# A change to a kernel

A Trainium2 kernel in raw Bass. Each change is traced through the code before it is run; then its result is given, and at the end why.

## The inputs

From the reference program:

~~~python
kernel_name = 'mk_xattn_ffn_d2_seqx_r2_54a787'
~~~

The reference program's inputs, by name, type and shape:

~~~text
x: float32 [2, 2048, 512]
ctx_1024: float32 [2, 128, 512]
itok_BxS_0_511: int32 [2, 2048]
L0_xattn_Wq: float32 [512, 512]
L0_xattn_Wkv: float32 [1024, 512]
L0_xattn_Wo: float32 [512, 512]
L0_ffn_rhs: float32 [512, 512]
L1_xattn_in_proj_weight: float32 [1536, 512]
L1_xattn_in_proj_bias: float32 [1536]
L1_xattn_out_w: float32 [512, 512]
L1_xattn_out_b: float32 [512]
L1_ffn_w_switch: float32 [512, 8]
L1_ffn_b_switch: float32 [8]
L1_ffn_w1: float32 [8, 512, 2048]
L1_ffn_b1: float32 [8, 2048]
L1_ffn_w2: float32 [8, 2048, 512]
L1_ffn_b2: float32 [8, 512]
~~~

## The kernel

This version passes the check below. Parts that the changes do not touch are left out, as marked.

~~~python
import numpy as np
import concourse.bass as bass
from concourse import mybir
from contextlib import ExitStack
P = 128
B, S, D = 2, 2048, 512
T = B * S
KEYS = 128
H, HD = 16, 32
KC = D // P
HPC = H // KC
SUP = 512
NSUB = SUP // P
NSUP = T // SUP
NSUP_B = NSUP // B
NT = T // P
E, F = 8, 2048
CAP = T // 2 // E
RT = CAP // P
NU, UF = 4, F // 4
UC = UF // P
# ... lines 22 to 29 left out
X_BANK = (0, 1, 0, 1)
NS = 2 * NSUP
RING = 6
def build(nc, x, ctxT, segT, seg, wq0, wkv0, wo0, rhs, wqkv1, bq1, bk1, bv1, wo1, bo1,
# ... lines 34 to 39 left out
    inv_dram = nc.dram_tensor("inv_scratch", [2, HPC, KC * SUP], fp32, kind="Internal").ap()
    x_tiles = x.rearrange("(n p) d -> n p d", p=P)
    x2_tiles = x2_dram.rearrange("(n p) d -> n p d", p=P)
    out_tiles = out.rearrange("(n p) d -> n p d", p=P)
    slot_tiles = slots_dram.rearrange("(n p) d -> n p d", p=P)
    ctx = ExitStack()
    with ctx:
# ... lines 47 to 50 left out
        def sb(name, shape, dt):
            return attn.enter_context(nc.sbuf_tensor(name, shape, dt))
        def sem(name):
            return ctx.enter_context(nc.semaphore(name))
        ident = keep("ident", [P, P], fp32)
# ... lines 56 to 66 stand in the diff
        c_raw = sb("c_raw", [P, RING, SUP], fp32)
        inv = sb("inv", [P, SUP], fp32)
        wo_hi, wo_lo = sb("wo_hi", [P, KC, D], f32r), sb("wo_lo", [P, KC, D], f32r)
        cT_hi = sb("cT_hi", [P, KC, SUP], f32r)
        with nc.sbuf_tensor("c_full", [P, KC, SUP], fp32) as c_full:
            pass
        cT_lo = sb("cT_lo", [P, KC, SUP], f32r)
        xb = sb("xb", [P, NSUB, D], fp32)
        xs0 = sb("xs0", [P, NSUB, ROW], fp32)
        xs1 = sb("xs1", [P, NSUB, ROW], fp32)
        xn = sb("xn", [P, NSUB, D], fp32)
# ... lines 78 to 101 left out
        t_shift = sb("t_shift", [P, NSUB], fp32)
# ... lines 103 to 110 left out
        wsw_sb = sb("wsw_sb", [P, KC, HD], fp32)
        bsw_sb = sb("bsw_sb", [P, 1], fp32)
        pick = sb("pick", [P, E], fp32)
        logits, expl = sb("logits", [P, NSUB, E], fp32), sb("expl", [P, NSUB, E], fp32)
        top8, top_at = sb("top8", [P, NSUB, 8], fp32), sb("top_at", [P, NSUB, 8], u32)
        route, psum_e, pmax, scale_t = (sb("route", [P, NSUB], fp32), sb("psum_e", [P, NSUB], fp32),
                                        sb("pmax", [P, NSUB], fp32), sb("scale_t", [P, NSUB], fp32))
        lane8 = sb("lane8", [P, E], fp32)
        onehot = sb("onehot", [P, NSUB, E], bf16)
        upto, onesb = sb("upto", [P, P], bf16), sb("onesb", [P, P], bf16)
        carry, place = sb("carry", [P, E], fp32), sb("place", [P, NSUB, E], fp32)
        pos, full = sb("pos", [P, NSUB], fp32), sb("full", [P, NSUB], fp32)
        slot_f, slot = sb("slot_f", [P, NSUB], fp32), sb("slot", [P, NSUB], u32)
        token_num = sb("token_num", [P, NT], i32)
        logP = q_sets[:, :, :].rearrange("p a b -> p (a b)").bitcast(fp32)
# ... lines 126 to 128 left out
        wk_stage = (probs[:, :, :], xn[:, :, :])
        wv_stage = (c_raw[:, 0:KC, :], xs0[:, :, 0:D])
        ctxT_sb = xb[:, 0:2, :].rearrange("p a (c n) -> p (a c) n", c=2)
        def flat(a):
# ... lines 133 to 138 stand in the diff
        moe = ExitStack()
        ctx.enter_context(moe)
        def mb(name, shape, dt):
            return moe.enter_context(nc.sbuf_tensor(name, shape, dt))
        NR = NU
# ... lines 144 to 156 left out
        e_var_eps = mb("e_var_eps", [P, RT], fp32)
        e_rstd = mb("e_rstd", [P, RT], fp32)
# ... lines 159 to 166 stand in the diff
                ("ctx", "wk0", "wv0", "wk1", "wv1", "wq0", "wo0", "wq1", "wo1", "rhs", "small", "bv", "bo")}
# ... lines 168 to 176 left out
        xb_load = [sem(f"xb_load{j}") for j in range(NSUB)]
# ... lines 178 to 182 left out
        q_done, q_hi_done, q_lo_done = sem("q_done"), sem("q_hi_done"), sem("q_lo_done")
        r_done, max_done, m_done, aux_done = sem("r_done"), sem("max_done"), sem("m_done"), sem("aux_done")
        st_done, exp_done = sem("st_done"), sem("exp_done")
        pv_done, craw_done, sum_done = sem("pv_done"), sem("craw_done"), sem("sum_done")
        inv_done, inv_store, invb_load = sem("inv_done"), sem("inv_store"), sem("invb_load")
        c_mul, c_hi_done, c_lo_done = sem("c_mul"), sem("c_hi_done"), sem("c_lo_done")
        o_done, res_done, xb_biased = sem("o_done"), sem("res_done"), sem("xb_biased")
# ... lines 190 to 194 left out
        rt_done, rt_evac, r_log, r_log_evac, r_lt, r_lt_evac = (
            sem("rt_done"), sem("rt_evac"), sem("r_log"), sem("r_log_evac"), sem("r_lt"), sem("r_lt_evac"))
# ... lines 197 to 203 stand in the diff
        tokn_load, tok_load, b2_load = sem("tokn_load"), sem("tok_load"), sem("b2_load")
# ... lines 205 to 208 left out
        e_y, e_yb, e_yout, e_id, y_store = sem("e_y"), sem("e_yb"), sem("e_yout"), sem("e_id"), sem("y_store")
# ... lines 210 to 216 stand in the diff
        def batch(s):
            return s % NSUP // NSUP_B
        def ahead(e, u, steps, more):
            if u + steps < NU:
                return e, u + steps
            return (e + 1, u + steps - NU) if more else None
        def mm3(out, a_hi, a_lo, b_hi, b_lo, start, stop):
            nc.tensor.matmul(out, a_hi, b_hi, start=start, stop=False)
            nc.tensor.matmul(out, a_hi, b_lo, start=False, stop=False)
            return nc.tensor.matmul(out, a_lo, b_hi, start=False, stop=stop)
        def wait(e, s, v):
            if not isinstance(v, int) or v > 0:
                e.wait_ge(s, v)
# ... lines 230 to 232 left out
        def cols128(n):
            return slice(n * P, (n + 1) * P)
        def head(g):
            return slice(HD * g, HD * (g + 1))
        def real(s):
            return 0 <= s < NS
        block = ctx.enter_context(nc.Block())
        @block.sync
        def _(sp):
            def load(dst, src, s):
                sp.dma_start(dst, src).then_inc(s, 16)
            def chunked(w):
                return w.rearrange("(k p) n -> p k n", p=P)
            def load_x(s, j, dst, sems):
                if layer(s) == 1:
                    sp.wait_ge(x2_store[j], 16 * (s - NSUP + 1))
                load(dst[:, j, :], (x_tiles, x2_tiles)[layer(s)][NSUB * (s % NSUP) + j, :, :], sems[j])
# ... lines 250 to 275 left out
            def w1_load(e, u):
                load(w1_raw[:, u, :, :], w1_u[e, u, :, :, :], w_load[0][u])
            def w2_load(e, u):
                load(w2_raw[:, u, :, :], w2_u[e, u, :, :, :], w_load[1][u])
            def unit_loads(e, u):
                wait(sp, w_lo_done[0], NU * (e - 1) + u + 1)
                w1_load(e, u)
                wait(sp, w_lo_done[1], NU * (e - 1) + u + 1)
                w2_load(e, u)
            def expert(e, more, units=True):
                for u in range(NU):
                    if units:
                        unit_loads(e, u)
# ... lines 289 to 295 stand in the diff
                        sp.wait_ge(xT_done, NSUB * (X - 1) + j + 1)
                        load_x(X, j, xa, xa_load)
                if 0 < X < NSUP:
                    sp.wait_ge(seg_clamped, X)
                    load_seg(X)
                if i == -1:
                    sp.wait_ge(wq_done, 1)
# ... lines 303 to 313 left out
                if i == 3:
                    sp.wait_ge(rhs_done, KC)
                    load(w_stage, chunked(wqkv1[:, 0:D]), ld_w["wq1"])
                if i == 7:
                    sp.wait_ge(wq_done, 2)
# ... lines 319 to 340 stand in the diff
                        if layer(TT) == 0:
# ... lines 342 to 356 stand in the diff
                expert(e, True)
            expert(E - 1, False)
        @block.gpsimd
        def _(pool):
# ... lines 361 to 401 left out
            def tail_root(s, h):
                inverse_root(t_var_eps[:, 2 * h:2 * h + 2], t_mean_var[:, 2 * h:2 * h + 2, 1],
                             t_rstd[:, 2 * h:2 * h + 2], t_aggr, NSUB * s + 2 * h + 2,
                             t_var, 2 * s + h + 1, t_rstd_done)
# ... lines 406 to 452 left out
            def bias_xb(s, j):
                pool.wait_ge(xb_load[j], 16 * (s + 1))
                if s == NSUP and j == 0:
                    pool.wait_ge(ld_w["bo"], 16)
                g_.tensor_tensor(xb[:, j, :], xb[:, j, :], bo_sb, ALU.add).then_inc(xb_biased, 1)
            def scatter_rows(s):
                wait_apart(pool, r_slot, s - NSUP + 1)
                if s == NSUP:
                    pool.wait_ge(slot_zero, 16 * E * RT)
                for j in range(NSUB):
# ... lines 463 to 469 stand in the diff
                if i == -2:
                    sets(0)
                    continue
                if real(O) and layer(O) == 1:
# ... lines 474 to 490 left out
                if i == 1:
                    pool.wait_ge(rhs_amax, 1)
                    pool.wait_ge(v_evac, 2 * B)
                    g_.partition_all_reduce(rscale[:, :], xn[:, 0, :], P,
                                            bass.bass_isa.ReduceOp.absmax).then_inc(rhs_all, 1)
                if real(O):
                    tail_root(O, 0)
                if 0 <= X < NSUP and X > 0:
# ... lines 499 to 504 stand in the diff
            def scatter(e):
                for r in range(RT):
                    wait_apart(pool, e_yout, RT * e + r + 1)
                    pool.indirect_dma_start(
                        out, bass.IndirectOffsetOnAxis(ap=tok_id[:, r:r + 1], axis=0),
# ... lines 510 to 515 stand in the diff
            scatter(E - 1)
            pool.wait_ge(y_store, 16 * E * RT)
        @block.scalar
        def _(act):
# ... lines 520 to 535 left out
            def exps(s, m):
                for g in range(HPC):
                    act.wait_ge(st_done, HPC * (KC * s + m) + g + 1)
                    if g == 0:
                        wait(act, sum_done, KC * s + m)
                    a.activation(probs[:, g, :], st_bank[g][:, :], ACT.Exp).then_inc(exp_done, 1)
            def q_high(s, m):
                act.wait_ge(q_done, KC * s + m + 1)
                wait(act, st_done, HPC * (KC * (s - 1) + m + 1))
                if layer(s) == 0:
                    a.activation(qT_hi[:, m, :], q_bank[:, :], ACT.Copy).then_inc(q_hi_done, 1)
                else:
                    a.activation(qT_hi[:, m, :], q_bank[:, :], ACT.Identity,
                                 bias=bq_sb[:, m:m + 1]).then_inc(q_hi_done, 1)
# ... lines 550 to 563 stand in the diff
                a.activation(xa[:, j, :], xa[:, j, :], ACT.Identity, bias=shift[:, j:j + 1],
                             scale=rstd[:, j:j + 1]).then_inc(xn_done, 1)
            def x_high(s, j):
                act.wait_ge(xT_done, NSUB * s + j + 1)
                wait(act, q_done, KC * s)
                a.activation(xT_hi[:, :, cols128(j)],
                             st_bank[X_BANK[j]][:, :].rearrange("p (k t) -> p k t", k=KC),
                             ACT.Copy).then_inc(xT_hi_done, 1)
            def aux_copy(s):
                act.wait_ge(m_done, s + 1)
                wait(act, st_done, HPC * KC * s)
                a.activation(aux[:, :], st_bank[3][:, :], ACT.Copy).then_inc(aux_done, 1)
            def tail_norm(s, j):
# ... lines 577 to 587 stand in the diff
                for j in (2 * h, 2 * h + 1):
                    a.activation(xn[:, j, :], xn[:, j, :], ACT.Identity, bias=magic[:, 0:1],
                                 scale=linv[:, j:j + 1]).then_inc(f_q, 1)
                wait(act, f_T, 2 * s + h)
                for j in (2 * h, 2 * h + 1):
                    act.wait_ge(f_q, NSUB * s + j + 1)
                    a.activation(zb[:, j % 2, :], xn[:, j, :], ACT.Identity, bias=magic[:, 1:2]).then_inc(f_z, 1)
            def z_copy(s, h):
                act.wait_ge(f_T, 2 * s + h + 1)
                wait(act, f_acc, NSUB * s + 2 * h)
                a.activation(zT[:, :, :, :].rearrange("p a k t -> p (a k t)"), o_bank[:, :].bitcast(bf16),
                             ACT.Copy).then_inc(f_T_evac, 1)
            def route_copy(s, j):
                act.wait_ge(rt_done, NSUB * (s - NSUP) + j + 1)
# ... lines 602 to 614 stand in the diff
            def wq_high(L):
                act.wait_ge(ld_w[f"wq{L}"], 16)
                wait(act, q_done, KC * NSUP * L)
                a.activation(wq_hi[:, :, :], w_stage, ACT.Copy, scale=SCALE).then_inc(wq_hi_done, 1)
            def wo_high(L):
                act.wait_ge(ld_w[f"wo{L}"], 16)
                wait(act, o_done, NT * L)
                a.activation(wo_hi[:, :, :], w_stage, ACT.Copy).then_inc(wo_hi_done, 1)
# ... lines 623 to 625 left out
            act.wait_ge(bias_scaled, 1)
# ... lines 627 to 633 stand in the diff
                if i > -2:
# ... lines 635 to 703 left out
                if mid:
                    c_copy(i, 3)
                if fr:
                    aux_copy(F)
                if i == NSUP - 2:
# ... lines 709 to 714 stand in the diff
                a.activation(w1_hi[:, u % 2, :, :], w1_raw[:, u, :, :], ACT.Copy).then_inc(w_hi_done[0], 1)
            def w2_high(e, u):
                act.wait_ge(w_load[1][u], 16 * (e + 1))
                wait(act, e_y, NU * e + u - 1)
                a.activation(w2_hi[:, u % 2, :, :], w2_raw[:, u, :, :], ACT.Copy).then_inc(w_hi_done[1], 1)
            def hidden(e, u):
                c = NU * e + u
                wait(act, e_hlo, c - 1)
                for f in range(UC):
                    if f % 2 == 0:
                        act.wait_ge(e_h, RT * c + f // 2 + 1)
                    a.activation(hid[:, u % 2, f, :], hT_bank[u % 2][f // 2][:, CAP * (f % 2):CAP * (f % 2 + 1)], ACT.Relu,
                                 bias=b1_sb[:, bass.ds(c * UC + f, 1)]).then_inc(e_relu, 1)
# ... lines 728 to 730 left out
            def rows_high(e):
                wait(act, e_h, RT * NU * e)
                for r in range(RT):
                    act.wait_ge(e_T, RT * e + r + 1)
                    a.activation(tT_hi[:, :, cols128(r)], tt_bank[r][:, :].rearrange("p (k t) -> p k t", k=KC),
                                 ACT.Copy).then_inc(e_T_hi, 1)
            act.wait_ge(sum_done, KC * NS)
# ... lines 738 to 743 stand in the diff
            w1_high(0, 1)
# ... lines 745 to 762 left out
        def _(dve):
# ... lines 764 to 881 left out
            def inverse(s, h):
                half = slice(SUP // 2 * h, SUP // 2 * (h + 1))
                if h == 0:
                    dve.wait_ge(sum_done, KC * (s + 1))
                    wait(dve, inv_store, 16 * s)
                v.reciprocal(inv[:, half], sum_bank[:, half]).then_inc(inv_done, 1)
            def c_scale(s, m):
                n = KC * s + m
# ... lines 890 to 900 stand in the diff
                if layer(s) == 0:
                    dve.wait_ge(xb_load[j], 16 * (s + 1))
                    wait(dve, x2_store[j], 16 * s)
                    if s == 0:
                        dve.wait_ge(v_done, 2 * B)
                else:
                    dve.wait_ge(xb_biased, NSUB * (s - NSUP) + j + 1)
# ... lines 908 to 914 stand in the diff
                    v.bn_stats(t_moments[:, j, :], xs_of(s)[:, j, 0:D]).then_inc(t_stats, 1)
                for j in (2 * h, 2 * h + 1):
                    wait_apart(dve, t_stats, NSUB * s + j + 1)
                    v.bn_aggr(t_mean_var[:, j, :], t_moments[:, j, :]).then_inc(t_aggr, 1)
            def tail_shift(s, h):
                two = slice(2 * h, 2 * h + 2)
                dve.wait_ge(t_rstd_done, 2 * s + h + 1)
                v.scalar_tensor_tensor(t_shift[:, two], t_mean_var[:, two, 0], -1.0, t_rstd[:, two],
                                       ALU.mult, ALU.mult).then_inc(t_shift_done, 1)
# ... lines 924 to 940 left out
            def link(ins):
                count[0] += 1
                ins.then_inc(r_step, 1)
                dve.wait_ge(r_step, count[0])
            def mark(ins):
                count[0] += 1
                ins.then_inc(r_step, 1)
# ... lines 948 to 954 stand in the diff
                    mark(v.max(top8[:, j, :], logits[:, j, :]))
                dve.wait_ge(r_step, count[0])
                v.tensor_tensor(expl[:, :, :], logits[:, :, :],
                                top8[:, :, 0:1].to_broadcast([P, NSUB, E]), ALU.subtract).then_inc(r_negtop, 1)
                for j in range(NSUB):
                    mark(v.max_index(top_at[:, j, :], top8[:, j, :], logits[:, j, :]))
                dve.wait_ge(r_step, count[0])
                link(v.tensor_copy(route[:, :], top_at[:, :, 0]))
                v.tensor_tensor(onehot[:, :, :], lane8[:, :].unsqueeze(1).to_broadcast([P, NSUB, E]),
                                route[:, :].unsqueeze(2).to_broadcast([P, NSUB, E]), ALU.is_equal)\
                    .then_inc(r_hot, 1)
            def place_tokens(s):
                n = s - NSUP
                dve.wait_ge(r_exp, n + 1)
                link(v.tensor_reduce(psum_e[:, :], expl[:, :, :], AX.X, ALU.add))
                link(v.reciprocal(pmax[:, :], psum_e[:, :]))
# ... lines 971 to 979 stand in the diff
                mark(v.tensor_scalar(full[:, :], pos[:, :], CAP + 0.5, float(NOWHERE), ALU.is_gt, ALU.mult))
                link(v.scalar_tensor_tensor(slot_f[:, :], route[:, :], float(CAP), pos[:, :], ALU.mult, ALU.add))
                link(v.tensor_tensor(slot_f[:, :], slot_f[:, :], full[:, :], ALU.add))
                mark(v.tensor_copy(xs_of(s)[:, :, D + 1], scale_t[:, :]))
                mark(v.tensor_copy(xs_of(s)[:, :, D].bitcast(i32), token_num[:, NSUB * n:NSUB * (n + 1)]))
                wait(dve, slot_store, 16 * NSUB * n)
# ... lines 986 to 992 stand in the diff
            v.tensor_copy(identb[:, :], ident[:, :]).then_inc(dve_consts, 1)
# ... lines 994 to 997 left out
            dve.wait_ge(ld_w["small"], 16 * len(SMALL))
# ... lines 999 to 1005 stand in the diff
                if i > -2:
                    if oo:
                        inverse(O, 0)
# ... lines 1009 to 1096 left out
                if i > -2 and oo:
                    tail_stat(O, 1)
                if i == NSUP - 2:
# ... lines 1100 to 1105 stand in the diff
                                ALU.subtract).then_inc(w_lo_done[0], 1)
            def w2_low(e, u):
                dve.wait_ge(w_hi_done[1], NU * e + u + 1)
# ... lines 1109 to 1130 left out
            def results(e):
# ... lines 1132 to 1135 left out
                for r in range(RT):
                    v.tensor_tensor(y_sb[:, r, :], y_bank[r][:, :], b2_sb[:, :], ALU.add).then_inc(e_yb, 1)
                v.tensor_copy(tok_id[:, :], tok[:, :, D].bitcast(i32)).then_inc(e_id, 1)
                for r in range(RT):
                    dve.wait_ge(e_yb, RT * e + r + 1)
                    v.scalar_tensor_tensor(y_sb[:, r, :], y_sb[:, r, :], tok[:, r, D + 1:D + 2], tok[:, r, 0:D],
# ... lines 1142 to 1147 stand in the diff
            rows_low(0)
            w1_low(0, 1)
# ... lines 1150 to 1171 left out
        def _(pe):
# ... lines 1173 to 1254 left out
            def scores(s, m):
# ... lines 1256 to 1279 left out
                for g in range(HPC):
                    t.matmul(st_bank[g][:, :], kaux[head(g), m, :], aux[head(g), :],
                             start=False, stop=True).then_inc(st_done, 1)
            def weighted(s, m):
                L, b, n = layer(s), batch(s), HPC * (KC * s + m + 1)
# ... lines 1285 to 1300 stand in the diff
                for g in range(HPC):
                    h = HPC * m + g
                    mm = t.matmul(pv_bank[head(g), :], v_sb[:, L, b, HD * h:HD * (h + 1)],
                                  probs[:, g, :], start=True, stop=True, tile_position=(0, HD * g))
                mm.then_inc(pv_done, 1)
                for g in range(HPC):
                    mm = t.matmul(sum_bank[head(g), :], ones_sum[:, m, :], probs[:, g, :],
                                  start=(m == 0), stop=(m == KC - 1), tile_position=(0, HD * g))
                mm.then_inc(sum_done, 1)
            def project_out(s, j):
                if j == 0:
                    pe.wait_ge(wo_done, layer(s) + 1)
                    if s == 0:
# ... lines 1314 to 1326 stand in the diff
                pe.wait_ge(f_z, NSUB * s + 2 * h + 2)
                if h == 0:
                    pe.wait_ge(res_done, NSUB * (s + 1))
# ... lines 1330 to 1332 left out
                for r in range(2):
                    for k in range(KC):
                        mm = t.transpose(bank[:, cols128(KC * r + k)], zb[:, r, cols128(k)], identb[:, :])
                mm.then_inc(f_T, 1)
            def int8_product(s, j):
# ... lines 1338 to 1340 left out
                if j < 2:
                    pe.wait_ge(exp_done, HPC * KC * (s + 2) + j + 1)
                elif j == 2:
                    pe.wait_ge(craw_done, KC * (s + 2) + 1)
                dst = (st_bank[0], st_bank[1], pv_bank, o_bank)[j]
                for k in range(KC):
                    mm = t.matmul(dst[:, :], zT[:, j % 2, k, :], rq[:, k, :], start=(k == 0), stop=(k == KC - 1))
                mm.then_inc(f_acc, 1)
# ... lines 1349 to 1385 stand in the diff
                pe.wait_ge(r_hot, s - NSUP + 1)
# ... lines 1387 to 1400 stand in the diff
                if i > -2:
# ... lines 1402 to 1480 left out
                if mid:
# ... lines 1482 to 1487 stand in the diff
                    wait(pe, e_T_lo, RT * (e - 1) + r + 1)
                    for k in range(KC):
                        mm = t.transpose(tt_bank[r][:, cols128(k)], tokn[:, r, cols128(k)], ident[:, :])
                    mm.then_inc(e_T, 1)
            def hidden(e, u):
# ... lines 1493 to 1497 left out
                for f in range(UC):
                    dst = hT_bank[u % 2][f // 2][:, CAP * (f % 2):CAP * (f % 2 + 1)]
                    for k in range(KC):
                        mm = mm3(dst, w1_hi[:, u % 2, k, cols128(f)], w1_lo[:, u % 2, k, cols128(f)],
# ... lines 1502 to 1539 left out
    bias = np.asarray(L1_xattn_in_proj_bias)
# ... lines 1541 to 1561 left out
~~~

## The check

Each version is built for the chip and then run in the instruction-level simulator with its race detector on. The run must end, and the outputs must be finite and agree with the reference within bounds. A version can fail by a data race, a semaphore race, a deadlock, NaN or inf, wrong values, a read of memory that it has not written, or a refusal by the build. The simulator fills memory that was never written with NaN and refuses most reads of bytes that still belong to an earlier tile. The race detector takes semaphore waits and drains, with what follows from them, as order. Queue order serves between TensorE's matmuls and transposes, except in the row-tile case below; on another engine it does not order a compute instruction's write after an earlier compute instruction's read, whatever the distance. It also counts as data races, when nothing orders them, two engines on one PSUM bank and 32-partition quadrant, reads included; two matmuls from different row tiles of one tiling mode into one bank and quadrant; and two Pool instructions in which different Q7 cores both read or both write the same 16 partitions, the cores being counted from each operand's start partition. A wait on an engine's compute instruction covers its earlier compute instructions. Most reads of SBUF or PSUM bytes last written under another tensor's name are refused, padding included.

## Change 1, to the kernel above

~~~diff
--- before.py
+++ after.py
@@ -56,11 +56,15 @@
         eps_half = keep("eps_half", [P, 8], fp32)
         b1_sb = keep("b1_sb", [P, E * NU * UC], fp32)
         wq_hi, wq_lo = sb("wq_hi", [P, KC, D], f32r), sb("wq_lo", [P, KC, D], f32r)
+        with nc.sbuf_tensor("c_raw_last", [P, KC // 2, SUP], fp32) as c_raw_last:
+            pass
         xT_hi, xT_lo = sb("xT_hi", [P, KC, SUP], f32r), sb("xT_lo", [P, KC, SUP], f32r)
         xa = sb("xa", [P, NSUB, D], fp32)
         k_row = sb("k_row", [P, KC, HPC * KEYS], f32r)
         kT_hi = sb("kT_hi", [P, 2, B, KC, KEYS], f32r)
         kT_lo = sb("kT_lo", [P, 2, B, KC, KEYS], f32r)
+        with nc.sbuf_tensor("c_full_last", [P, KC, SUP], fp32) as c_full_last:
+            pass
         qT_hi, qT_lo = sb("qT_hi", [P, KC, SUP], f32r), sb("qT_lo", [P, KC, SUP], f32r)
         probs = sb("probs", [KEYS, HPC, SUP], fp32)
         v_sb = sb("v_sb", [KEYS, 2, B, D], fp32)
@@ -133,6 +137,15 @@
             return a.rearrange("p a b -> p (a b)").bitcast(fp32).rearrange("p (k t) -> p k t", k=KC)
         xrT = (flat(rq[:, 0:2, :]), flat(rq[:, 2:4, :]), flat(zb[:, :, :]),
                zT[:, :, :, :].rearrange("p a k t -> p (a k t)").bitcast(fp32).rearrange("p (k t) -> p k t", k=KC))
+        LAST = NS - 1
+        def raw_of(s, m):
+            if s == LAST and m >= KC // 2:
+                return c_raw_last[:, m - KC // 2, :]
+            return c_raw[:, (KC * s + m) % RING, :]
+        def c_of(s):
+            return (c_full, cT_hi, cT_lo) if s < LAST else (c_full_last, qT_lo, qT_hi)
+        def xn_of(s):
+            return probs if s == LAST - 1 else xn
         def xs_of(s):
             return xs0 if s < NSUP or (s - NSUP) % 2 else xs1
         attn.close()
@@ -159,8 +172,17 @@
         tok_id = mb("tok_id", [P, RT], u32)
         banks = [ctx.enter_context(nc.psum_tensor(f"bank{i}", [P, 512], fp32)) for i in range(8)]
         st_bank, pv_bank, sum_bank, o_bank, q_bank = banks[0:4], banks[4], banks[5], banks[6], banks[7]
-        counts = pv_bank[:, 2 * NSUB * E:(3 * NSUB + 1) * E]
         hT_bank, y_bank, tt_bank = (banks[0:2], banks[6:8]), banks[2:4], banks[4:6]
+        def out_bank(s, j):
+            return st_bank[0] if s >= LAST - 1 and j % 2 else o_bank
+        def rt_bank(s, j):
+            if s >= LAST - 1:
+                return st_bank[1 + j % 2]
+            return (o_bank, pv_bank if s < LAST - 2 else q_bank)[j % 2]
+        def log_bank(s):
+            return q_bank if s in (LAST - 2, LAST) else pv_bank
+        def counts(s):
+            return log_bank(s)[:, 2 * NSUB * E:(3 * NSUB + 1) * E]
         def r_bank(m, j):
             return (st_bank[j], (st_bank[2], st_bank[3], pv_bank, q_bank)[j])[m == KC - 1]
         ld_w = {n: sem("ld_" + n) for n in
@@ -197,7 +219,7 @@
         r_step, r_negtop, r_exp, r_hot, r_cum, r_place, r_slot, r_plain = (
             sem("r_step"), sem("r_negtop"), sem("r_exp"), sem("r_hot"), sem("r_cum"), sem("r_place"),
             sem("r_slot"), sem("r_plain"))
-        plain_store, slot_store = sem("plain_store"), sem("slot_store")
+        plain_store, plain_late, slot_store = sem("plain_store"), sem("plain_late"), sem("slot_store")
         w_load = [[sem(f"w{n}_load{r}") for r in range(NR)] for n in (1, 2)]
         w_hi_done = [sem(f"w{n}_hi_done") for n in (1, 2)]
         w_lo_done = [sem(f"w{n}_lo_done") for n in (1, 2)]
@@ -210,7 +232,8 @@
         SMALL = [(seg_col[:, :], segT), (bq_sb[:, :], bq1), (bk_sb[:, :], bk1),
                  (wsw_sb[:, :, 0:E], wsw.rearrange("(k p) n -> p k n", p=P)), (bsw_sb[0:E, :], bsw), (b1_sb[:, :], b1)]
         ROUTE_STEPS = 22
-        PLAIN_ALL = 16 * NT
+        PLAIN_ALL = 16 * NSUB * (NSUP - 2)
+        LATE_ALL = 16 * NSUB * 2
         SLOTS_ALL = 16 * NT
         def layer(s):
             return s // NSUP
@@ -289,7 +312,22 @@
                 if more:
                     rows_load(e + 1)
                 result_loads(e)
-            for i in range(-2, NS + 2):
+            def inverse_rows(s):
+                sp.wait_ge(inv_done, 2 * (s + 1))
+                load(inv_dram[s % 2, :, :].rearrange("g (m n) -> (g m) n", m=KC), inv[0:P:8, :], inv_store)
+                sp.wait_ge(inv_store, 16 * (s + 1))
+                if s < LAST:
+                    wait(sp, o_done, NSUB * s)
+                else:
+                    sp.wait_ge(st_done, HPC * KC * NS)
+                for g in range(HPC):
+                    load(c_of(s)[0][head(g), :, :].rearrange("p m n -> p (m n)"),
+                         inv_dram[s % 2, g:g + 1, :].to_broadcast([HD, KC * SUP]), invb_load)
+            def plain_rows(s, j):
+                n = NSUB * (s - NSUP) + j
+                sp.wait_ge(r_plain, n + 1)
+                load(out_tiles[n, :, :], xn_of(s)[:, j, :], plain_store if s < LAST - 1 else plain_late)
+            for i in range(-2, NS - 1):
                 F, X, O, TT = i + 1, i + 2, i - 1, i - 2
                 if X > 0 and real(X):
                     for j in range(NSUB):
@@ -319,22 +357,8 @@
                     load(w_stage, chunked(wo1), ld_w["wo1"])
                     sp.wait_ge(slot_zero, 16 * E * RT)
                     load(bo_sb, bo1.to_broadcast([P, D]), ld_w["bo"])
-                if i == NS - 1:
-                    sp.wait_ge(q_done, KC * NS)
-                    for u in range(NU):
-                        w1_load(0, u)
-                if i == NS:
-                    sp.wait_ge(st_done, HPC * KC * NS)
-                    for u in range(NU):
-                        w2_load(0, u)
                 if real(O):
-                    sp.wait_ge(inv_done, 2 * (O + 1))
-                    load(inv_dram[O % 2, :, :].rearrange("g (m n) -> (g m) n", m=KC), inv[0:P:8, :], inv_store)
-                    sp.wait_ge(inv_store, 16 * (O + 1))
-                    wait(sp, o_done, NSUB * O)
-                    for g in range(HPC):
-                        load(c_full[head(g), :, :].rearrange("p m n -> p (m n)"),
-                             inv_dram[O % 2, g:g + 1, :].to_broadcast([HD, KC * SUP]), invb_load)
+                    inverse_rows(O)
                 if real(TT):
                     for j in range(NSUB):
                         n = NSUB * TT + j
@@ -342,15 +366,36 @@
                             sp.wait_ge(x2_done, n + 1)
                             load(x2_tiles[n, :, :], xs0[:, j, 0:D], x2_store[j])
                         else:
-                            n -= NT
-                            sp.wait_ge(r_plain, n + 1)
-                            load(out_tiles[n, :, :], xn[:, j, :], plain_store)
-                if real(O) and real(O + 1):
+                            plain_rows(TT, j)
+                if real(O):
                     for j in range(NSUB):
                         sp.wait_ge(res_done, NSUB * O + j + 1)
                         load_x(O + 1, j, xb, xb_load)
+            inverse_rows(LAST - 1)
+            inverse_rows(LAST)
+            for j in range(2):
+                sp.wait_ge(res_done, NSUB * (LAST - 1) + j + 1)
+                load_x(LAST, j, xb, xb_load)
+            for j in range(NSUB):
+                plain_rows(LAST - 2, j)
+            for j in range(2, NSUB):
+                sp.wait_ge(res_done, NSUB * (LAST - 1) + j + 1)
+                load_x(LAST, j, xb, xb_load)
+            sp.wait_ge(q_done, KC * NS)
+            for u in range(NU):
+                if u == NU // 2:
+                    sp.wait_ge(c_mul, KC * NS)
+                w1_load(0, u)
+            for j in range(NSUB):
+                plain_rows(LAST - 1, j)
+            sp.wait_ge(st_done, HPC * KC * NS)
+            for u in range(NU):
+                w2_load(0, u)
+            for j in range(NSUB):
+                plain_rows(LAST, j)
             sp.wait_ge(slot_store, SLOTS_ALL)
             sp.wait_ge(plain_store, PLAIN_ALL)
+            sp.wait_ge(plain_late, LATE_ALL)
             rows_load(0)
             expert(0, True, units=False)
             with sp.Fori(1, E - 1) as e:
@@ -463,7 +508,7 @@
                     pool.indirect_dma_start(
                         slots_dram, bass.IndirectOffsetOnAxis(ap=slot[:, j:j + 1], axis=0),
                         xs_of(s)[:, j, :], None, bounds_check=E * CAP - 1, oob_is_err=False).then_inc(slot_store, 16)
-            for i in range(-2, NS + 2):
+            for i in range(-2, NS - 1):
                 F, X, O, TT = i + 1, i + 2, i - 1, i - 2
                 mid = real(i)
                 int8_tail = real(TT) and layer(TT) == 0
@@ -499,6 +544,19 @@
                     sets(X)
                 if real(O):
                     tail_root(O, 1)
+            for j in range(NSUB):
+                bias_xb(LAST - 1, j)
+            scatter_rows(LAST - 2)
+            tail_root(LAST - 1, 0)
+            bias_xb(LAST, 0)
+            bias_xb(LAST, 1)
+            tail_root(LAST - 1, 1)
+            bias_xb(LAST, 2)
+            bias_xb(LAST, 3)
+            tail_root(LAST, 0)
+            tail_root(LAST, 1)
+            scatter_rows(LAST - 1)
+            scatter_rows(LAST)
             def roots(e):
                 inverse_root(e_var_eps[:, :], e_mean_var[:, :, 1], e_rstd[:, :], e_aggr, RT * (e + 1),
                              e_rstd_step, e + 1, e_rstd_done)
@@ -510,6 +568,7 @@
                         y_sb[:, r, :], None, bounds_check=T - 1, oob_is_err=False).then_inc(y_store, 16)
             roots(0)
             pool.wait_ge(plain_store, PLAIN_ALL)
+            pool.wait_ge(plain_late, LATE_ALL)
             with pool.Fori(0, E - 1) as e:
                 roots(e + 1)
                 scatter(e)
@@ -550,14 +609,21 @@
             def c_copy(s, m):
                 n = KC * s + m
                 act.wait_ge(pv_done, n + 1)
-                wait(act, c_mul, n + 1 - RING)
+                if s == LAST and m >= KC // 2:
+                    act.wait_ge(q_done, KC * NS)
+                else:
+                    wait(act, c_mul, n + 1 - RING)
                 if n < RING:
                     act.wait_ge(v_done, B)
-                a.activation(c_raw[:, n % RING, :], pv_bank[:, :], ACT.Copy).then_inc(craw_done, 1)
+                a.activation(raw_of(s, m), pv_bank[:, :], ACT.Copy).then_inc(craw_done, 1)
             def c_high(s, m):
                 act.wait_ge(c_mul, KC * s + m + 1)
-                wait(act, o_done, NSUB * s)
-                a.activation(cT_hi[:, m, :], c_full[:, m, :], ACT.Copy).then_inc(c_hi_done, 1)
+                if s < LAST:
+                    wait(act, o_done, NSUB * s)
+                else:
+                    act.wait_ge(st_done, HPC * KC * NS)
+                full, hi, lo = c_of(s)
+                a.activation(hi[:, m, :], full[:, m, :], ACT.Copy).then_inc(c_hi_done, 1)
             def x_norm(s, j):
                 if j == 0:
                     act.wait_ge(x_shift, s + 1)
@@ -577,11 +643,13 @@
                 act.wait_ge(t_shift_done, 2 * s + j // 2 + 1)
                 if s <= NSUP:
                     wait(act, x2_done, NSUB * (s - 1) + j + 1)
+                elif s == LAST - 1:
+                    act.wait_ge(sum_done, KC * NS)
                 else:
-                    act.wait_ge(plain_store, 16 * NSUB * (s - NSUP))
+                    act.wait_ge(plain_store, 16 * NSUB * min(s - NSUP, NSUP - 2))
                 if s == 0:
                     act.wait_ge(rhs_done, KC)
-                a.activation(xn[:, j, :], xs_of(s)[:, j, 0:D], ACT.Identity, bias=t_shift[:, j:j + 1],
+                a.activation(xn_of(s)[:, j, :], xs_of(s)[:, j, 0:D], ACT.Identity, bias=t_shift[:, j:j + 1],
                              scale=t_rstd[:, j:j + 1]).then_inc(tn_done, 1)
             def quantise(s, h):
                 act.wait_ge(f_linv, 2 * s + h + 1)
@@ -602,13 +670,13 @@
                 if s == NSUP:
                     act.wait_ge(f_acc, NT)
                 wait(act, r_log, s - NSUP)
-                a.activation(xrT[j], (o_bank, pv_bank)[j % 2][:, :].rearrange("p (k t) -> p k t", k=KC), ACT.Copy).then_inc(rt_evac, 1)
+                a.activation(xrT[j], rt_bank(s, j)[:, :].rearrange("p (k t) -> p k t", k=KC), ACT.Copy).then_inc(rt_evac, 1)
             def logits_bias(s):
                 act.wait_ge(r_log, s - NSUP + 1)
                 wait(act, r_lt, s - NSUP)
                 if s == NSUP:
                     act.wait_ge(st_done, HPC * KC * NSUP)
-                a.activation(logP, pv_bank[:, :], ACT.Identity, bias=bsw_sb[:, 0:1]).then_inc(r_log_evac, 1)
+                a.activation(logP, log_bank(s)[:, :], ACT.Identity, bias=bsw_sb[:, 0:1]).then_inc(r_log_evac, 1)
             def choice_exp(s):
                 act.wait_ge(r_negtop, s - NSUP + 1)
                 a.activation(expl[:, :, :], expl[:, :, :], ACT.Exp).then_inc(r_exp, 1)
@@ -627,7 +695,7 @@
             for j in range(NSUB):
                 x_norm(0, j)
             wq_high(0)
-            for i in range(-2, NS + 2):
+            for i in range(-2, NS - 1):
                 F, X, O, TT = i + 1, i + 2, i - 1, i - 2
                 mid, fr, xx, oo, tt = real(i), real(F), real(X), real(O), real(TT)
                 int8_tail, route_tail = tt and layer(TT) == 0, tt and layer(TT) == 1
@@ -709,6 +777,46 @@
                     wq_high(1)
                 if i == NSUP:
                     wo_high(1)
+            route_copy(LAST - 2, 0)
+            route_copy(LAST - 2, 1)
+            exps(LAST, 0)
+            tail_norm(LAST - 2, 2)
+            tail_norm(LAST - 2, 3)
+            c_copy(LAST, 0)
+            exps(LAST, 1)
+            route_copy(LAST - 2, 2)
+            route_copy(LAST - 2, 3)
+            c_copy(LAST, 1)
+            exps(LAST, 2)
+            logits_bias(LAST - 2)
+            c_copy(LAST, 2)
+            exps(LAST, 3)
+            for m in range(KC):
+                c_high(LAST - 1, m)
+            c_copy(LAST, 3)
+            choice_exp(LAST - 2)
+            tail_norm(LAST - 1, 0)
+            tail_norm(LAST - 1, 1)
+            for m in range(KC):
+                c_high(LAST, m)
+            route_copy(LAST - 1, 0)
+            route_copy(LAST - 1, 1)
+            tail_norm(LAST - 1, 2)
+            tail_norm(LAST - 1, 3)
+            route_copy(LAST - 1, 2)
+            route_copy(LAST - 1, 3)
+            logits_bias(LAST - 1)
+            choice_exp(LAST - 1)
+            tail_norm(LAST, 0)
+            tail_norm(LAST, 1)
+            route_copy(LAST, 0)
+            route_copy(LAST, 1)
+            tail_norm(LAST, 2)
+            tail_norm(LAST, 3)
+            route_copy(LAST, 2)
+            route_copy(LAST, 3)
+            logits_bias(LAST)
+            choice_exp(LAST)
             def w1_high(e, u):
                 act.wait_ge(w_load[0][u], 16 * (e + 1))
                 wait(act, e_h, RT * (NU * e + u - 1))
@@ -738,6 +846,7 @@
             act.wait_ge(o_done, NSUB * NS)
             w2_high(0, 0)
             act.wait_ge(plain_store, PLAIN_ALL)
+            act.wait_ge(plain_late, LATE_ALL)
             act.wait_ge(slot_store, 16 * NT)
             w1_high(0, 0)
             rows_high(0)
@@ -890,11 +999,13 @@
                 if m == 0:
                     dve.wait_ge(invb_load, 16 * HPC * (s + 1))
                     dve.wait_ge(craw_done, KC * (s + 1))
-                v.tensor_tensor(c_full[:, m, :], c_raw[:, n % RING, :], c_full[:, m, :],
+                full = c_of(s)[0]
+                v.tensor_tensor(full[:, m, :], raw_of(s, m), full[:, m, :],
                                 ALU.mult).then_inc(c_mul, 1)
             def c_low(s, m):
                 dve.wait_ge(c_hi_done, KC * s + m + 1)
-                v.tensor_tensor(cT_lo[:, m, :], c_full[:, m, :], cT_hi[:, m, :].bitcast(fp32),
+                full, hi, lo = c_of(s)
+                v.tensor_tensor(lo[:, m, :], full[:, m, :], hi[:, m, :].bitcast(fp32),
                                 ALU.subtract).then_inc(c_lo_done, 1)
             def residual(s, j):
                 dve.wait_ge(o_done, NSUB * s + j + 1)
@@ -908,7 +1019,7 @@
                     wait(dve, slot_store, 16 * NSUB * (s - NSUP - 1))
                     if s in (NSUP, NSUP + 1):
                         dve.wait_ge(x2_store[j], 16 * NSUP)
-                v.tensor_tensor(xs_of(s)[:, j, 0:D], o_bank[:, :], xb[:, j, :], ALU.add).then_inc(res_done, 1)
+                v.tensor_tensor(xs_of(s)[:, j, 0:D], out_bank(s, j)[:, :], xb[:, j, :], ALU.add).then_inc(res_done, 1)
             def tail_stat(s, h):
                 for j in (2 * h, 2 * h + 1):
                     dve.wait_ge(res_done, NSUB * s + j + 1)
@@ -948,7 +1059,7 @@
             def choose(s):
                 n = s - NSUP
                 dve.wait_ge(r_lt, n + 1)
-                v.tensor_copy(logits[:, :, :], pv_bank[:, 0:NSUB * E].rearrange("p (j e) -> p j e", e=E))\
+                v.tensor_copy(logits[:, :, :], log_bank(s)[:, 0:NSUB * E].rearrange("p (j e) -> p j e", e=E))\
                     .then_inc(r_lt_evac, 1)
                 wait_apart(dve, r_lt_evac, n + 1)
                 for j in range(NSUB):
@@ -971,9 +1082,9 @@
                 link(v.reciprocal(psum_e[:, :], pmax[:, :]))
                 link(v.tensor_tensor(scale_t[:, :], pmax[:, :], psum_e[:, :], ALU.mult))
                 dve.wait_ge(r_cum, n + 1)
-                link(v.tensor_tensor(place[:, :, :], counts[:, 0:NSUB * E].rearrange("p (j e) -> p j e", e=E),
+                link(v.tensor_tensor(place[:, :, :], counts(s)[:, 0:NSUB * E].rearrange("p (j e) -> p j e", e=E),
                                      carry[:, :].unsqueeze(1).to_broadcast([P, NSUB, E]), ALU.add))
-                link(v.tensor_tensor(carry[:, :], counts[:, NSUB * E:(NSUB + 1) * E], carry[:, :], ALU.add))
+                link(v.tensor_tensor(carry[:, :], counts(s)[:, NSUB * E:(NSUB + 1) * E], carry[:, :], ALU.add))
                 dve.sem_inc(r_place, 1)
                 link(v.tensor_tensor(place[:, :, :], place[:, :, :], onehot[:, :, :], ALU.mult))
                 link(v.tensor_reduce(pos[:, :], place[:, :, :], AX.X, ALU.add))
@@ -986,7 +1097,7 @@
                 v.tensor_scalar(slot[:, :], slot_f[:, :], -1.0, 0.0, ALU.add, ALU.add).then_inc(r_slot, 1)
                 assert count[0] == ROUTE_STEPS * (n + 1)
             def plain(s, j):
-                v.scalar_tensor_tensor(xn[:, j, :], xn[:, j, :], scale_t[:, j:j + 1], xs_of(s)[:, j, 0:D],
+                v.scalar_tensor_tensor(xn_of(s)[:, j, :], xn_of(s)[:, j, :], scale_t[:, j:j + 1], xs_of(s)[:, j, 0:D],
                                        ALU.mult, ALU.add).then_inc(r_plain, 1)
             x_stat(0)
             dve.wait_ge(consts_ready, 2)
@@ -999,7 +1110,7 @@
             v.tensor_scalar(bq_sb[:, :], bq_sb[:, :], SCALE, 0.0, ALU.mult, ALU.add).then_inc(bias_scaled, 1)
             last_key()
             wq_low(0)
-            for i in range(-2, NS + 2):
+            for i in range(-2, NS - 1):
                 F, X, O, TT = i + 1, i + 2, i - 1, i - 2
                 mid, fr, xx, oo, tt = real(i), real(F), real(X), real(O), real(TT)
                 int8_tail, route_tail = tt and layer(TT) == 0, tt and layer(TT) == 1
@@ -1100,6 +1211,47 @@
                     wq_low(1)
                 if i == NSUP:
                     wo_low(1)
+            inverse(LAST - 1, 0)
+            tail_shift(LAST - 2, 1)
+            inverse(LAST - 1, 1)
+            for m in range(KC):
+                c_scale(LAST - 1, m)
+            for m in range(KC):
+                c_low(LAST - 1, m)
+            inverse(LAST, 0)
+            inverse(LAST, 1)
+            residual(LAST - 1, 0)
+            choose(LAST - 2)
+            residual(LAST - 1, 1)
+            place_tokens(LAST - 2)
+            tail_stat(LAST - 1, 0)
+            residual(LAST - 1, 2)
+            tail_shift(LAST - 1, 0)
+            for j in range(NSUB):
+                plain(LAST - 2, j)
+            residual(LAST - 1, 3)
+            tail_stat(LAST - 1, 1)
+            for m in range(KC):
+                c_scale(LAST, m)
+            tail_shift(LAST - 1, 1)
+            for m in range(KC):
+                c_low(LAST, m)
+            residual(LAST, 0)
+            choose(LAST - 1)
+            residual(LAST, 1)
+            tail_stat(LAST, 0)
+            residual(LAST, 2)
+            tail_shift(LAST, 0)
+            residual(LAST, 3)
+            tail_stat(LAST, 1)
+            place_tokens(LAST - 1)
+            tail_shift(LAST, 1)
+            for j in range(NSUB):
+                plain(LAST - 1, j)
+            choose(LAST)
+            place_tokens(LAST)
+            for j in range(NSUB):
+                plain(LAST, j)
             def w1_low(e, u):
                 dve.wait_ge(w_hi_done[0], NU * e + u + 1)
                 v.tensor_tensor(w1_lo[:, u % 2, :, :], w1_raw[:, u, :, :], w1_hi[:, u % 2, :, :].bitcast(fp32),
@@ -1142,6 +1294,7 @@
                                            ALU.mult, ALU.add).then_inc(e_yout, 1)
             w2_low(0, 0)
             dve.wait_ge(plain_store, PLAIN_ALL)
+            dve.wait_ge(plain_late, LATE_ALL)
             dve.wait_ge(slot_store, SLOTS_ALL)
             rows_norm(0)
             w1_low(0, 0)
@@ -1285,16 +1438,16 @@
                 pe.wait_ge(exp_done, n)
                 wait(pe, craw_done, KC * s + m)
                 if m == 0:
-                    if s - 2 >= NSUP:
+                    if NSUP <= s - 2 < LAST - 2:
                         pe.wait_ge(rt_evac, NSUB * (s - 2 - NSUP) + 2)
                     if s == 0:
                         pe.wait_ge(v_evac, B)
                     wait(pe, inv_done, 2 * s)
                 elif m == 1 and 0 <= s - 2 < NSUP:
                     pe.wait_ge(f_deq, NSUB * (s - 2) + 3)
-                elif m == 1 and s - 2 >= NSUP:
+                elif m == 1 and NSUP <= s - 2 < LAST - 2:
                     pe.wait_ge(r_log_evac, s - 2 - NSUP + 1)
-                elif m == 2 and s - 2 >= NSUP:
+                elif m == 2 and NSUP <= s - 2 < LAST - 2:
                     pe.wait_ge(r_place, s - 2 - NSUP + 1)
                 elif m == KC - 1 and real(s + 1):
                     pe.wait_ge(max_done, NSUB * (KC * (s + 1) + 3) + 3)
@@ -1314,13 +1467,14 @@
                         pe.wait_ge(v_evac, 2 * B)
                     if 0 <= s - 1 < NSUP:
                         pe.wait_ge(f_deq, NSUB * s)
-                    elif s > NSUP:
+                    elif NSUP < s < LAST:
                         pe.wait_ge(rt_evac, NSUB * (s - NSUP))
-                wait(pe, res_done, NSUB * s + j)
+                wait(pe, res_done, NSUB * s + j - (s >= LAST - 1 and j > 0))
+                c_hi, c_lo = c_of(s)[1:]
                 for k in range(KC):
                     if j == 0:
                         pe.wait_ge(c_lo_done, KC * s + k + 1)
-                    mm = mm3(o_bank[:, :], cT_hi[:, k, cols128(j)], cT_lo[:, k, cols128(j)],
+                    mm = mm3(out_bank(s, j)[:, :], c_hi[:, k, cols128(j)], c_lo[:, k, cols128(j)],
                              wo_hi[:, k, :], wo_lo[:, k, :], k == 0, k == KC - 1)
                 mm.then_inc(o_done, 1)
             def int8_transpose(s, h):
@@ -1349,37 +1503,44 @@
             def route_transpose(s, j):
                 n = s - NSUP
                 pe.wait_ge(tn_done, NSUB * s + j + 1)
-                if j == 0:
+                if s >= LAST - 1:
+                    pe.wait_ge(rt_evac, NSUB * n + j - 1)
+                elif j == 0:
                     pe.wait_ge(res_done, NSUB * (s + 1))
+                elif j == 1 and s < LAST - 2:
+                    pe.wait_ge(craw_done, KC * (s + 2))
+                    wait(pe, r_place, n)
                 elif j == 1:
-                    pe.wait_ge(craw_done, KC * min(s + 2, NS))
-                    wait(pe, r_place, n)
+                    pe.wait_ge(q_lo_done, KC * NS)
                 elif j == 2:
                     pe.wait_ge(rt_evac, NSUB * n + 1)
                 else:
                     pe.wait_ge(rt_evac, NSUB * n + 2)
-                    if real(s + 2):
+                    if s < LAST - 2:
                         pe.wait_ge(craw_done, KC * (s + 2) + 1)
-                dst = (o_bank, pv_bank)[j % 2]
+                dst = rt_bank(s, j)
                 for k in range(KC):
-                    mm = t.transpose(dst[:, cols128(k)], xn[:, j, cols128(k)], ident[:, :])
+                    mm = t.transpose(dst[:, cols128(k)], xn_of(s)[:, j, cols128(k)], ident[:, :])
                 mm.then_inc(rt_done, 1)
             def route_logits(s):
                 n = s - NSUP
                 pe.wait_ge(consts_ready, 7)
                 pe.wait_ge(rt_evac, NSUB * (n + 1))
+                if s >= LAST - 1:
+                    pe.wait_ge(craw_done, KC * NS)
+                    pe.wait_ge(r_place, n - 1)
                 for j in range(NSUB):
                     for k in range(KC):
-                        mm = t.matmul(pv_bank[head(k), cols128(j)], wsw_sb[:, k, :], xrT[j][:, k, :],
+                        mm = t.matmul(log_bank(s)[head(k), cols128(j)], wsw_sb[:, k, :], xrT[j][:, k, :],
                                       start=True, stop=True, tile_position=(0, HD * k))
                 mm.then_inc(r_log, 1)
             def logits_back(s):
                 n = s - NSUP
                 wait_apart(pe, r_log_evac, n + 1)
-                if real(s + 2):
+                if s < LAST - 2:
                     pe.wait_ge(craw_done, KC * (s + 2) + 2)
                 for j in range(NSUB):
-                    mm = t.matmul(pv_bank[:, E * j:E * (j + 1)], logP[:, cols128(j)], pick[:, :],
+                    mm = t.matmul(log_bank(s)[:, E * j:E * (j + 1)], logP[:, cols128(j)], pick[:, :],
                                   start=True, stop=True)
                 mm.then_inc(r_lt, 1)
             def route_counts(s):
@@ -1387,14 +1548,14 @@
                 for j in range(NSUB + 1):
                     for k in range(min(j, NSUB - 1) + 1):
                         full_tile = k < j
-                        mm = t.matmul(counts[:, E * j:E * (j + 1)], (onesb if full_tile else upto)[:, :],
+                        mm = t.matmul(counts(s)[:, E * j:E * (j + 1)], (onesb if full_tile else upto)[:, :],
                                       onehot[:, k, :], start=(k == 0), stop=(k == min(j, NSUB - 1)))
                 mm.then_inc(r_cum, 1)
             pe.wait_ge(ld_w["ctx"], 16)
             for m in range(KC):
                 project_k(0, m)
             pe.wait_ge(consts_ready, 1)
-            for i in range(-2, NS + 2):
+            for i in range(-2, NS - 1):
                 F, X, O, TT = i + 1, i + 2, i - 1, i - 2
                 mid, fr, xx, oo, tt = real(i), real(F), real(X), real(O), real(TT)
                 int8_tail, route_tail = tt and layer(TT) == 0, tt and layer(TT) == 1
@@ -1482,6 +1643,41 @@
                     weighted(i, 3)
                 if fr:
                     maxima(F)
+            route_transpose(LAST - 2, 0)
+            route_transpose(LAST - 2, 1)
+            scores(LAST, 0)
+            weighted(LAST, 0)
+            scores(LAST, 1)
+            route_transpose(LAST - 2, 2)
+            route_transpose(LAST - 2, 3)
+            weighted(LAST, 1)
+            scores(LAST, 2)
+            route_logits(LAST - 2)
+            weighted(LAST, 2)
+            scores(LAST, 3)
+            logits_back(LAST - 2)
+            weighted(LAST, 3)
+            project_out(LAST - 1, 0)
+            project_out(LAST - 1, 1)
+            route_counts(LAST - 2)
+            project_out(LAST - 1, 2)
+            project_out(LAST - 1, 3)
+            route_transpose(LAST - 1, 0)
+            route_transpose(LAST - 1, 1)
+            project_out(LAST, 0)
+            route_transpose(LAST - 1, 2)
+            route_transpose(LAST - 1, 3)
+            project_out(LAST, 1)
+            route_logits(LAST - 1)
+            project_out(LAST, 2)
+            logits_back(LAST - 1)
+            project_out(LAST, 3)
+            route_counts(LAST - 1)
+            for j in range(NSUB):
+                route_transpose(LAST, j)
+            route_logits(LAST)
+            logits_back(LAST)
+            route_counts(LAST)
             def rows_transpose(e):
                 for r in range(RT):
                     pe.wait_ge(e_xn, RT * e + r + 1)
~~~

### Trace

1. Hunks in order.
 - `c_raw_last` (4 KiB) reserves and frees space under `xT_hi`; `c_full_last` (8 KiB) does so under `qT_hi`.
 - `raw_of`, `c_of` and `xn_of` redirect supers 14 and 15 (LAST=15): `c_raw_last`, `c_full_last`/`qT_lo`/`qT_hi`, `probs`.
 - `out_bank`, `rt_bank`, `log_bank` and `counts(s)` redirect PSUM to `st_bank[0..2]` and `q_bank`.
 - `plain_late` is added; PLAIN_ALL=16\*4\*6, LATE_ALL=16\*8.
 - SP, Pool, ACT, DVE and PE loops stop after i=14; straight tails cover i=15, 16 and 17.
 - Waits in `c_copy`, `c_high`, `tail_norm`, `weighted`, `project_out`, `route_transpose`, `route_logits` and `logits_back` change. Expert prologues gain `plain_late`.

2. Does `c_raw_last` meet live `xT_hi`? `c_copy(15,2)` and `(15,3)` wait `q_done` 64, the last projection reading xT. The reader is `c_scale(15,m)` under the same name, after `craw_done` 64. `w1_raw` units are 8 KiB; units 0 and 1 cover wq_hi and wq_lo if the overlay starts there, and units 2 and 3 cover xT. SP waits `c_mul` 64 before unit 2. Closed.

3. Are ring slots safe? Super 14 uses n=56..59, slots 2,3,4,5. `c_copy(15,0)` and `(15,1)` use slots 0 and 1 with `c_mul` 55 and 56. No live slot is overwritten.

4. Is `c_full_last` over `qT_hi` safe? SP waits `st_done` 256 before the broadcasts, so scores have stopped reading qT. Four heads of 32 partitions fill all 128. `c_high(15)` writes `qT_lo`. `c_low(15)` reads `full[m]` and writes `qT_hi[m]`, the same bytes element for element in one instruction. The PE then reads both under the names that wrote them.

5. Can `invb_load` mix supers 14 and 15? `inverse_rows(15)` needs `inv_done` 32. DVE issues `inverse(15,·)` only after `c_scale(14,0)` waited for `invb_load` 960. No mixing, and each `inv_store` is waited to its full count.

6. `st_bank[0]` in `project_out(14,1)`: `weighted(15,3)` earlier on PE waited `exp_done` 256, so exps no longer read it. The waits for super 14 are `res_done` 56,56,57,58, and for super 15 60,60,61,62. j=2 reuses `o_bank` after residual 57 or 61; j=3 reuses `st_bank[0]` after 58 or 62. Each bank's reader is covered.

7. `route_transpose(14,j)` waits `rt_evac` 23,24,25,26; `(15,j)` waits 27,28,29,30. Banks alternate `st_bank[1]`, `st_bank[2]`; (14,2) needs (14,0) evacuated, count 25, and (15,0) needs count 27. Exact.

8. `route_transpose(13,1)` writes `q_bank` after `q_lo_done` 64. The maxima also use `q_bank` through `r_bank(3,3)`. `weighted(i,3)` waits a max count for the next super before `maxima(F)` is called, so `maxima(F)` looks like the final gathering, which needs every maximum. Its body is left out; no fault is shown.

9. `log_bank`: 13 and 15 in q_bank, 14 in pv_bank. `route_logits(14)` waits `craw_done` 64 and `r_place` 5, so super 12's counts have been read. `route_logits(15)` waits `r_place` 6, so super 13's counts have been read. `route_counts` waits `r_hot`, after `choose` has read its bank. The stationary operand spans 128 rows, so only column tiles differ.

10. Does removal of the m=0,1,2 waits in `weighted(15)` hurt? Super 13 no longer uses pv_bank. Super 12 used it last, and `weighted(14,2)` waited `r_place` 5. Closed.

11. Deadlock trace.
 - `weighted(15,3)` needs exps(15,3) and `c_copy(15,2)`, both before c_high(14) on ACT. It frees `inverse(15,·)`, then `residual(14,0)`.
 - `choose(13)` needs `logits_back(13)`, already issued. `place_tokens(13)` needs `choice_exp(13)`, after `c_copy(15,3)`.
 - Pool then runs `scatter_rows(13)` and `tail_root(14,0)`, which DVE's `tail_shift(14,0)` awaits.
 - `plain(13)` precedes `residual(14,3)`. SP's stores of 13 precede xb loads 2 and 3, which only `residual(15,2)` and later need.
 - `choose(14)` needs `logits_back(14)` after `project_out(15,2)`, whose `res_done` 61 comes from `residual(15,0)`, earlier on DVE. `tail_root(15,1)` needs `tail_stat(15,1)`, before `place_tokens(14)`. No cycle.

12. Single-buffer statistics: `t_aggr` for 15 follows `o_done` 62, which follows `route_transpose(14,3)` and so `tn_done` 60. Old t_rstd and t_shift values have been read. For super 14, `r_slot` 6 and `r_exp` 6 cover tail_norm(13,3). Closed.

13. xs0 serves 13 and 15. `residual(15,j)` waits `slot_store` 384, six supers scattered. `plain(13)` is covered through PE's wait on `res_done` 60. `place_tokens` waits 384 for 14 and 448 for 15 before rewriting slot. `choose(14)` rewrites onehot after `r_lt` 7, a PE instruction later than `route_counts(13)`. Each choose/place pair keeps 22 steps and no other `link` stands between.

14. `tail_norm(15)` rewrites `xn` after `plain_store` 384, which includes super 13. `tail_norm(14)` writes `probs` after `sum_done` 64. The late stores read `probs` and `xn` and count 128 in `plain_late`, which is complete.

15. Does any expert write hit `probs` while late stores read it? `w2_high(0,0)` waits only `sum_done` and `o_done`, and `w2_low(0,0)` follows `w_hi_done`, both before `plain_late`. The layout from w1_raw to w2_lo is left out. If w2_lo[0] lay on `probs`, `plain_rows(14)` would have to be ordered before it by something other than `plain_late`. The lines shown do not place it there. The question stays open.

16. Weighing. The redirected PSUM banks, ring, statistics and queue orders close by exact counts. The riskiest new access visible is the in-place `c_full_last`/`qT_hi` pair, closed by `sp.wait_ge(st_done, HPC * KC * NS)`. The open risk is the expert overlay on `probs`. The forecast is a pass.

Verdict before the run: it passes the check (chance of passing: 66 in 100).

### Result

The version passed the check. It also gave the right result on a Trainium2 chip.

## Why change 1 passed

A near version deadlocked:

~~~text
DeadlockException: Deadlock detected!
simulate(): machine quiescent with 5 timeline(s) still parked — deadlock:
  Core 0: PE waits for ACT, ACT waits for PE.
  The program has branches, so an instruction said to be still to come may never run.
  Core 0: PE is stuck at I-12885 (EventSemaphore, just before kernel.py:247): rt_evac (Sem199) is 26 and must be >= 28. ACT I-3564 (Activation, kernel.py:673) would add 1, but comes 1 instruction after I-3563, where ACT is stuck; 5 more instructions would add to it.
[cut]
~~~

From that version to this one:

~~~diff
--- before.py
+++ after.py
@@ -1468,5 +1468,5 @@
                     if 0 <= s - 1 < NSUP:
                         pe.wait_ge(f_deq, NSUB * s)
-                    elif s > NSUP:
+                    elif NSUP < s < LAST:
                         pe.wait_ge(rt_evac, NSUB * (s - NSUP))
                 wait(pe, res_done, NSUB * s + j - (s >= LAST - 1 and j > 0))
~~~

The easiest place to break is the tail order on PE: `route_transpose(LAST - 1, 1)`, `project_out(LAST, 0)`, `route_transpose(LAST - 1, 2)`. The line that keeps it live is `elif NSUP < s < LAST:`. With `elif s > NSUP:`, `project_out(15, 0)` waits for `rt_evac` of 4\*(15-8)=28. Supers 8 to 13 give 24 and `route_copy(14,0)` and `(14,1)` give 26, exactly the message's value. Counts 27 and 28 come from `route_copy(14,2)` and `(14,3)`, whose `rt_done` PE would raise only after this wait. ACT therefore stops too, likely at the wait in `route_copy(14,2)`. The message's one activation plus five more make the six remaining copies up to 32.

Dropping the wait is safe. `rt_bank(14, j)` is `st_bank[1]` or `st_bank[2]`, while `out_bank(15, 0)` is `o_bank`. The last route copies from `o_bank` belong to super 13, and `route_logits(13)` already waited for 24. The last residual reading `o_bank` before that product is `residual(14,2)`, covered by `res_done` of 60. Super 14 keeps its wait for 24. The deciding rule, that a queue stopped at a wait issues nothing after it, comes from the code's order and the message.

The trace in hindsight. The forecast was right, but the trace missed the closest risk. Step 11 ends "No cycle" without testing `project_out(15,0)` against `rt_evac`; steps 6 and 7 give the `res_done` counts (60 for that call) and the bank split that make the dropped wait safe, without joining them. Step 15 is false in "`w2_high(0,0)` waits only `sum_done` and `o_done`": its body also waits for `w_load[1][0]` of 16, through `act.wait_ge(w_load[1][u], 16 * (e + 1))`. The other counts recompute as stated, among them 960, 384, 448 and 128. Steps 2, 8 and 15 rested on left-out lines. The pass settles their doubts for the simulated run: no race was found on `probs`, the weight overlay or `q_bank`.

To carry over. When a software-pipelined tail is reordered so that a product runs between transposes of the previous stage, compare each inherited wait's count with what the same queue has issued so far, and check that any dropped wait's bank is guarded by another count.
